# A change to a kernel

A Trainium2 kernel in raw Bass. Each change is traced through the code before it is run; then its result is given, and at the end why.

## The inputs

The reference program's inputs, by name, type and shape:

~~~text
L0_attn_x: float32 [2, 1024, 512]
L0_attn_Wq: float32 [512, 512]
L0_attn_Wk: float32 [512, 512]
L0_attn_Wv: float32 [512, 512]
L0_attn_Wg: float32 [512, 512]
L0_attn_Wo: float32 [512, 512]
L0_attn_gamma: float32 [512]
L0_attn_beta: float32 [512]
L0_ffn_base_w: float32 [512, 512]
L0_ffn_base_b: float32 [512]
L0_ffn_router_w: float32 [8, 512]
L0_ffn_router_b: float32 [8]
L0_ffn_lora_A: float32 [8, 512, 16]
L0_ffn_lora_B: float32 [8, 16, 512]
L1_attn_Wq: float32 [512, 512]
L1_attn_Wk: float32 [512, 512]
L1_attn_Wv: float32 [512, 512]
L1_attn_Wo: float32 [512, 512]
L1_attn_Wbeta: float32 [512, 16]
L1_attn_ln_w: float32 [16, 32]
L1_attn_ln_b: float32 [16, 32]
L1_attn_Wg1: float32 [512, 32]
L1_attn_Wg2: float32 [32, 512]
L1_attn_norm_w: float32 [512]
L1_ffn_gate_weight: float32 [16, 512]
L1_ffn_e_score_correction_bias: float32 [16]
L1_ffn_gate_proj: float32 [16, 352, 512]
L1_ffn_up_proj: float32 [16, 352, 512]
L1_ffn_down_proj: float32 [16, 512, 352]
L1_ffn_shared_gate_w: float32 [704, 512]
L1_ffn_shared_up_w: float32 [704, 512]
L1_ffn_shared_down_w: float32 [512, 704]
~~~

## The kernel

This version passes the check below. Parts that the changes do not touch are left out, as marked.

~~~python
from contextlib import ExitStack
import numpy as np
import concourse.bass as bass
from concourse import mybir
ALU = mybir.AluOpType
ACT = mybir.ActivationFunctionType
F32 = mybir.dt.float32
F32R = mybir.dt.float32r
U32 = mybir.dt.uint32
AX = mybir.AxisListType.X
P = 128
B, L, D, H = 2, 1024, 512, 16
DH = D // H
KC = D // P
NT = L // P
HG = P // DH
SUB = 32
NSUB = P // SUB
EXPERTS, RANK = 8, 16
FULL_RATE = 256
TTT = 16
NCH = P // TTT
MOE_E, MOE_I, MOE_G, TOP = 16, 352, 4, 6
NS = 2
SLOTS = 2 * P
FULL = (B * L * TOP + MOE_E * (SLOTS - 1)) // SLOTS
PAIRS = (FULL + 2) // 2
TILES = 2 * PAIRS + 2
# ... lines 29 to 32 left out
        self.sem, self.per = nc.alloc_semaphore(name=name), per
# ... lines 34 to 39 left out
class Phase:
    def __init__(self, nc, name):
        self.nc, self.name, self.counters, self.stack = nc, name, [], ExitStack()
    def counter(self, name, per=1):
# ... lines 44 to 46 left out
    def counters_of_two(self, name, per=1):
        return [self.counter(f"{name}{b}", per) for b in range(2)]
    def sb(self, name, shape, dt=F32):
        return self.stack.enter_context(self.nc.sbuf_tensor(f"{self.name}_{name}", shape, dt))
    def sb2(self, name, shape, dt=F32):
        return [self.sb(f"{name}{b}", shape, dt) for b in range(2)]
# ... lines 53 to 59 left out
def exact3(pe, out, hi, lo, whi, wlo, start=True, stop=True, n=KC):
    for c in range(n):
        pe.matmul(out, hi(c), whi(c), start=start and c == 0, stop=False, skip_group_check=True)
        pe.matmul(out, lo(c), whi(c), start=False, stop=False, skip_group_check=True)
        last = pe.matmul(out, hi(c), wlo(c), start=False, stop=stop and c == n - 1, skip_group_check=True)
# ... lines 65 to 98 left out
class Norm:
# ... lines 100 to 113 left out
    def guesses(self, nc, act, i):
# ... lines 115 to 117 left out
        nc.scalar.activation(self.w[:, 2:3], self.w[:, 1:2], ACT.Exp, scale=-0.5).then_inc(self.guess.sem, 1)
# ... lines 119 to 136 left out
class RowNorm:
# ... lines 138 to 148 left out
    def guesses(self, act, n):
        act.wait_ge(self.var, n + 1)
        self.log.step(act, self.nc.scalar.activation(self.w[:, 1:2], self.w[:, 0:1], ACT.Ln))
        self.nc.scalar.activation(self.w[:, 2:3], self.w[:, 1:2], ACT.Exp, scale=-0.5).then_inc(self.guess, 1)
# ... lines 153 to 160 left out
def gated_recurrence(nc, K, bank, a):
# ... lines 162 to 166 left out
    wl = {n: top.enter_context(nc.sbuf_tensor(f"gla_{n}_lo", [P, KC, D], F32R)) for n in names}
    stage = [top.enter_context(nc.sbuf_tensor(f"gla_stage{k}", [P, KC, D], F32)) for k in range(NSTAGE)]
    ph = Phase(nc, "gla")
    PJ, BK = bank[0:4], bank[4:8]
# ... lines 171 to 177 stand in the diff
    xTh, xTl = ph.sb2("xTh", [P, KC, P], F32R), ph.sb2("xTl", [P, KC, P], F32R)
# ... lines 179 to 192 stand in the diff
    flat = "p c t -> p (c t)"
    chunks = "p (c n) -> p c n"
    az_done = Chain(nc, "gla_az")
    def rows(name, n):
        return a[name][n * P:(n + 1) * P, :]
    with nc.Block() as block:
        @block.sync
        def _(sp):
# ... lines 201 to 213 left out
                sp.wait_ge(s["x1"], n + 1)
                sp.dma_start(rows("x1", n), x1[n % 2][:]).then_inc(x1_out[n % 2], 16)
            weight(0)
            columns(0)
# ... lines 218 to 224 stand in the diff
            weight(4)
            residual(0)
            residual(1)
            columns(2)
# ... lines 229 to 231 left out
                store(n)
                if n + 2 < N:
                    residual(n + 2)
            for b in range(2):
# ... lines 236 to 269 stand in the diff
            nc.scalar.preload_act_table_set("natural_log_exp_and_others")
            def lead_weight(k):
                act.wait_ge(w_in[k % NSTAGE], 16 * (k // NSTAGE + 1))
                src = stage[k % NSTAGE]
# ... lines 274 to 280 stand in the diff
            def lead_x(n):
                act.wait_ge(xT_in[n % 2], 16 * (n // 2 + 1))
                if n >= 2:
                    act.wait_ge(s["k"], n - 1)
                nc.scalar.copy(xTh[n % 2][:], xT[n % 2][:]).then_inc(s["xh"], 1)
            def gate(n):
# ... lines 287 to 290 left out
                az_done.step(act, nc.scalar.activation(az[:], az[:], ACT.Exp, scale=-1.0))
                nc.scalar.activation(az[:], az[:], ACT.Ln, bias=1.0).then_inc(az_done.sem, 1)
                az_done.count += 1
            def values(n):
# ... lines 295 to 297 left out
                nc.scalar.copy(V[n % 2][:], PJ[1][:]).then_inc(s["V"], 1)
            def grown(n):
                act.wait_ge(s["R"], n + 1)
                if n:
                    act.wait_ge(s["Qr"], n)
                nc.scalar.activation(eR[:], BK[0][:], ACT.Exp).then_inc(s["eR"], 1)
            def shrunk(n):
                if n:
                    act.wait_ge(s["Kr"], n)
                nc.scalar.activation(enR[:], BK[0][:], ACT.Exp, scale=-1.0).then_inc(s["enR"], 1)
                if n:
                    act.wait_ge(s["Sh"], (NSUB + 1) * n)
                nc.scalar.activation(decay[:].rearrange("p c n -> p (c n)"), BK[1][:, 0:KC * (NSUB + 1)],
                                     ACT.Exp).then_inc(s["decay"], 1)
            def turned(n):
                act.wait_ge(s["QTp"], n + 1)
                if n:
                    act.wait_ge(s["y"], n)
                nc.scalar.copy(QT[:].rearrange(flat), PJ[2][:]).then_inc(s["QT"], 1)
                act.wait_ge(s["KTp"], n + 1)
                nc.scalar.copy(KT[:].rearrange(flat), PJ[3][:]).then_inc(s["KT"], 1)
            def lead_y(n):
                act.wait_ge(s["yTp"], n + 1)
                if n:
                    act.wait_ge(s["o"], n)
                nc.scalar.copy(yTh[:].rearrange(flat), YT[:]).then_inc(s["yTh"], 1)
            lead_weight(0)
            lead_x(0)
# ... lines 326 to 331 left out
            for n in range(N + 1):
# ... lines 333 to 341 left out
                    gate(n + 1)
                    values(n + 1)
                if n == 0:
                    act.wait_ge(s["shift_p"], 1)
                    nc.scalar.copy(shift[:], BK[3][:]).then_inc(s["shift"], 1)
                if n < N:
                    turned(n)
                if n + 2 < N:
                    lead_x(n + 2)
                if n:
                    nx.guesses(act, n - 1)
        @block.vector
        def _(dve):
            def trail_weight(k):
                dve.wait_ge(s["wh"], k + 1)
                dve.wait_ge(w_in[k % NSTAGE], 16 * (k // NSTAGE + 1))
                src, name = stage[k % NSTAGE], names[k]
# ... lines 359 to 365 stand in the diff
                last.then_inc(s["wl"], 1)
            def trail_x(n):
                dve.wait_ge(s["xh"], n + 1)
                dve.wait_ge(xT_in[n % 2], 16 * (n // 2 + 1))
                nc.vector.tensor_tensor(xTl[n % 2][:], xT[n % 2][:], xTh[n % 2][:].bitcast(F32), ALU.subtract).then_inc(s["xl"], 1)
            def gate(n):
                dve.wait_ge(az_done.sem, 3 * (n + 1))
                if n:
                    dve.wait_ge(s["R"], n)
                nc.vector.scalar_tensor_tensor(g[:], PJ[0][:], 0.0, az[:], ALU.min, ALU.subtract).then_inc(s["g"], 1)
            def decayed(n):
                dve.wait_ge(s["q"], n + 1)
                dve.wait_ge(s["eR"], n + 1)
                nc.vector.scalar_tensor_tensor(Qr[:], PJ[2][:], float(DH) ** -0.5, eR[:], ALU.mult, ALU.mult).then_inc(s["Qr"], 1)
# ... lines 380 to 399 stand in the diff
                ny.newton(dve, n)
                if n:
                    dve.wait_ge(s["yTp"], n)
                ny.apply(yn[:], Y[:]).then_inc(s["yn"], 1)
# ... lines 404 to 424 left out
            for n in range(N + 1):
                if n:
                    y_normed(n - 1)
                if n < N:
                    decayed(n)
                if n:
                    trail_y(n - 1)
# ... lines 432 to 438 stand in the diff
                    trail_x(n + 2)
                if n < N:
                    masked(n)
                if n:
                    x_normed(n - 1)
        @block.tensor
        def _(pe):
            def project(n, m):
                name, made = (("Wg", "z"), ("Wv", "v"), ("Wq", "q"), ("Wk", "k"))[m]
                b = n % 2
                exact3(pe, PJ[m][:], lambda c: xTh[b][:, c, :], lambda c: xTl[b][:, c, :],
                       lambda c: wh[name][:, c, :], lambda c: wl[name][:, c, :]).then_inc(s[made], 1)
# ... lines 451 to 457 stand in the diff
                                     start=True, stop=True, skip_group_check=True)
                last.then_inc(s["R"], 1)
            def key_values(n):
                pe.wait_ge(s["V"], n + 1)
                pe.wait_ge(s["Kr"], n + 1)
                pe.wait_ge(s["enR"], n + 1)
                pe.wait_ge(s["decay"], n + 1)
                if n:
                    pe.wait_ge(s["yTl"], n)
# ... lines 467 to 475 stand in the diff
                for src, dst, made in ((Qr, PJ[2], "QTp"), (Kr, PJ[3], "KTp")):
                    for c in range(KC):
                        last = pe.transpose(dst[:, c * P:(c + 1) * P], src[:, c * P:(c + 1) * P], ident[:])
                    last.then_inc(s[made], 1)
            def scores(n):
                pe.wait_ge(s["QT"], n + 1)
                pe.wait_ge(s["KT"], n + 1)
                pe.wait_ge(s["kvm"], NSUB * (n + 1))
# ... lines 484 to 505 stand in the diff
                for c in range(KC):
                    last = pe.transpose(YT[:, c * P:(c + 1) * P], yn[:, c * P:(c + 1) * P], ident[:])
                last.then_inc(s["yTp"], 1)
            def out_proj(n):
                pe.wait_ge(s["yTl"], n + 1)
                if n + 1 < N:
                    pe.wait_ge(s["kvm"], NSUB * (n + 1) + 1)
                exact3(pe, OUT[:], lambda c: yTh[:, c, :], lambda c: yTl[:, c, :],
                       lambda c: wh["Wo"][:, c, :], lambda c: wl["Wo"][:, c, :]).then_inc(s["o"], 1)
            def beta_shift():
                pe.wait_ge(s["beta_all"], 1)
                pe.wait_ge(w_in[4 % NSTAGE], 16 * (4 // NSTAGE + 1))
                for c in range(KC):
                    last = pe.matmul(BK[3][:], beta_all[:, c, :], stage[4 % NSTAGE][:, c, :], start=(c == 0), stop=(c == KC - 1))
# ... lines 520 to 524 left out
            for n in range(N + 1):
# ... lines 526 to 535 left out
                if more:
                    pe.wait_ge(s["V"], n + 1)
                    project(n + 1, 1)
                if n < N:
                    key_values(n)
# ... lines 541 to 545 left out
                if more:
                    pe.wait_ge(s["QT"], n + 1)
# ... lines 548 to 557 left out
def by_chunk(t):
    return t.rearrange("p (g j d) -> p g j d", g=KC, j=HG)
def heads_of(t):
    return t.rearrange("p (h d) -> p h d", h=H)
def lora_and_projections(nc, K, bank, a):
# ... lines 563 to 570 left out
    ph = Phase(nc, "ffn")
    bk = [bank[0:4], bank[4:8]]
    ident = ph.sb("ident", [P, P])
# ... lines 574 to 576 left out
    x1, xb = ph.sb2("x1", [P, D]), ph.sb2("xb", [P, D])
    xh, xl = ph.sb2("xh", [P, KC, P], F32R), ph.sb2("xl", [P, KC, P], F32R)
    lg, top8 = ph.sb2("lg", [P, EXPERTS]), ph.sb2("top8", [P, 8])
    idx, idf = ph.sb2("idx", [P, 8], U32), ph.sb2("idf", [P, 8])
    mask, ex, tot, neg = ph.sb2("mask", [P, EXPERTS]), ph.sb2("ex", [P, EXPERTS]), ph.sb2("tot", [P, 2]), ph.sb2("neg", [P, 1])
    mid, mh, ml = ph.sb2("mid", [P, P]), ph.sb2("mh", [P, P], F32R), ph.sb2("ml", [P, P], F32R)
    x2 = ph.sb2("x2", [P, D])
    q3, kn, sq, sg = ph.sb2("q3", [P, D]), ph.sb2("kn", [P, D]), ph.sb2("sq", [P, D]), ph.sb2("sg", [P, D])
    qe, one = ph.sb2("qe", [P, D]), ph.sb("one", [P, 1])
    kw = ph.sb2("kw", [P, 6, H])
    te = ph.sb2("te", [P, HG, KC, DH + 1])
    w_all, b_all, tm = ph.sb("w_all", [P, D]), ph.sb("b_all", [P, D]), ph.sb2("tm", [P, HG, KC])
    g1, g1T = ph.sb2("g1", [P, DH]), ph.sb2("g1T", [DH, P])
    qT, kT = ph.sb2("qT", [P, NCH, KC, HG, TTT]), ph.sb2("kT", [P, NCH, KC, HG, TTT])
    kk, own = ph.sb2("kk", [P, D]), ph.sb("own", [P, HG])
    def spread(dst, src):
        for j in range(HG):
            last = nc.scalar.activation(dst[:, :, :, j].rearrange("p n g t -> p g n t"), src[:].rearrange("p (g n t) -> p g n t", g=KC, t=TTT),
                                        ACT.Copy, scale=own[:, j:j + 1])
        return last
    s = {}
    for n, per in [("x1_in", 16), ("xb", 1), ("x1T", 1), ("x1h", 1), ("x1l", 1), ("lm", 1), ("lg", 1), ("top", 1),
                   ("idx", 1), ("idf", 1), ("m1", 1), ("mask", 1), ("neg", 1), ("ex", 1), ("em", 1), ("tot", 1), ("inv", 1),
                   ("gate", 1), ("mid", 1), ("midT", 1), ("mh", 1), ("ml", 1), ("ffn", 1), ("r", 1), ("x2", 1),
                   ("x2T", 1), ("x2h", 1), ("x2l", 1), ("bg", 1), ("q", 1), ("k", 1), ("v", 1), ("q3", 1), ("eta", 1),
                   ("sq", 1), ("ss", 1), ("kn1", 1), ("kn2", 1), ("kn3", 1), ("kn4", 1), ("m1b", 1), ("m2b", 1), ("kr", 1), ("kn", 1), ("te", 1), ("tb", 1), ("tw", 1), ("ts", 1), ("tm", 1), ("tc", 1),
                   ("eta2", 1), ("qTp", 1), ("kTp", 1), ("qT", 1), ("kT", 1), ("g1", 1), ("g1Tp", 1), ("g1T", 1), ("gt", 1), ("sg", 1),
# ... lines 604 to 607 left out
    consts = ph.counter("consts", 16 * 8)
    ones_made = ph.counter("ones", 1)
    with nc.Block() as block:
# ... lines 611 to 613 left out
        def _(sp):
            for t, src in ((ident, K["ident"]), (base_b, a["base_b"]), (router_b, a["router_b"]), (order, K["order"]),
                           (wg2, a["Wg2"]), (w_all, a["w_all"]), (b_all, a["b_all"]), (own, K["own"])):
                sp.dma_start(t[:], src).then_inc(consts.sem, 16)
# ... lines 618 to 621 left out
            def store(b, i):
# ... lines 623 to 627 left out
                by_step = a["kk"][bass.ds((i * 2 + (b - 2)) * HG * TTT, HG * TTT), :].rearrange("(j t) (n e) -> j n t e", j=HG, n=NCH)
                for j in range(HG):
# ... lines 630 to 647 left out
        def _(pool):
# ... lines 649 to 651 left out
            pool.wait_ge(consts.sem, consts.now(1))
# ... lines 653 to 662 left out
            def goals(b, i):
                pool.wait_ge(s["te"][b].sem, s["te"][b].now(i))
                body = te[b][:, :, :, 0:DH]
                nc.gpsimd.tensor_tensor(body, b_all[:].rearrange("p (j g d) -> p j g d", j=HG, g=KC), body, ALU.subtract).then_inc(s["tb"][b].sem, 1)
                pool.wait_ge(s["tb"][b].sem, s["tb"][b].now(i))
                nc.gpsimd.tensor_tensor(body, body, w_all[:].rearrange("p (j g d) -> p j g d", j=HG, g=KC), ALU.mult).then_inc(s["tw"][b].sem, 1)
            def centred(b, i):
                pool.wait_ge(s["tm"][b].sem, s["tm"][b].now(i))
                body = te[b][:, :, :, 0:DH]
                nc.gpsimd.tensor_tensor(body, body, tm[b][:].unsqueeze(3).to_broadcast([P, HG, KC, DH]), ALU.subtract).then_inc(s["tc"][b].sem, 1)
# ... lines 673 to 686 left out
        def _(act):
            act.wait_ge(consts.sem, consts.now(1))
# ... lines 689 to 708 left out
            def keys_root(b, i):
# ... lines 710 to 712 left out
                nc.scalar.activation(kw[b][:, 2], kw[b][:, 1], ACT.Exp, scale=-0.5).then_inc(s["kn3"][b].sem, 1)
            def sigmoid(b, i, dst, src, e, log, made):
                nc.scalar.activation(dst[:], src, ACT.Exp, scale=-1.0).then_inc(s[e][b].sem, 1)
                act.wait_ge(s[e][b].sem, s[e][b].now(i))
                nc.scalar.activation(dst[:], dst[:], ACT.Ln, bias=one[:, 0:1]).then_inc(s[log][b].sem, 1)
                act.wait_ge(s[log][b].sem, s[log][b].now(i))
                nc.scalar.activation(dst[:], dst[:], ACT.Exp, scale=-1.0).then_inc(s[made][b].sem, 1)
            def gate_inputs(b, i):
                nc.scalar.activation(kw[b][:, 5], bk[b][1][:, 0:H], ACT.Exp, scale=-1.0).then_inc(s["eta_e"][b].sem, 1)
# ... lines 722 to 724 left out
            def turned(b, i, more):
# ... lines 726 to 730 left out
                nc.scalar.copy(kk[b][:].rearrange("p (j g d) -> p g j d", j=HG, d=DH), by_chunk(kn[b][:])).then_inc(s["kk"][b].sem, 1)
# ... lines 732 to 763 left out
        def _(dve):
            dve.wait_ge(consts.sem, consts.now(1))
# ... lines 766 to 772 left out
            def route(b, i):
# ... lines 774 to 787 left out
                nc.vector.tensor_tensor(mid[b][:].rearrange("p (e r) -> p e r", e=EXPERTS),
                                        bk[b][1][:, 0:P].rearrange("p (e r) -> p e r", e=EXPERTS),
                                        ex[b][:].unsqueeze(2).to_broadcast([P, EXPERTS, RANK]), ALU.mult).then_inc(s["mid"][b].sem, 1)
# ... lines 791 to 863 left out
        def _(pe):
            pe.wait_ge(consts.sem, consts.now(1))
# ... lines 866 to 879 left out
            def lora_lead(b, i):
                pe.wait_ge(s["mid"][b].sem, s["mid"][b].now(i))
                pe.wait_ge(s["g1T"][b].sem, s["g1T"][b].last(i))
                pe.transpose(bk[b][3][:, 0:P], mid[b][:], ident[:]).then_inc(s["midT"][b].sem, 1)
# ... lines 884 to 892 left out
            def turns(b, i, more):
                pe.wait_ge(s["g1"][b].sem, s["g1"][b].now(i))
                pe.wait_ge(s["kn"][b].sem, s["kn"][b].now(i))
                pe.transpose(bk[b][3][0:DH, 0:P], g1[b][:], ident[:]).then_inc(s["g1Tp"][b].sem, 1)
# ... lines 897 to 935 left out
def ttt_recurrence(nc, K, bank, a):
    ST, NI = NCH, NT
    STEPS, HALF = ST * NI, ST // 2
    ph = Phase(nc, "ttt")
# ... lines 940 to 946 left out
    KQ = ph.sb2("KQ", [P, 2, B, ST, G, R64])
# ... lines 948 to 969 left out
    with nc.Block() as block:
        @block.sync
        def _(sp):
            for t, src in ((tri, K["tri"]), (seq, K["seq"]), (w_row, a["ln_w"])):
                sp.dma_start(t[:] if len(t.shape) < 3 else t[:].rearrange("p g d -> p (g d)"), src).then_inc(s["consts"], 16)
            def load(i):
# ... lines 976 to 979 left out
                for k, name in enumerate(("ks", "qs")):
                    for b in range(B):
                        dst = KQ[f][:, k, b].rearrange("p n g t -> p (n g t)")
                        sp.dma_start(dst, rows(name, i)[b * P:(b + 1) * P, :]).then_inc(in_KQ[f], 16)
# ... lines 984 to 994 left out
            def store(i):
                sp.wait_ge(s["qh"], ST * (i + 1))
                for b in range(B):
                    dst = rows("qh", i)[b * P:(b + 1) * P, :].rearrange("(n t) (j e) -> j t n e", t=TTT, j=HG)
                    for j in range(HG):
                        r = slice(b * R64 + j * TTT, b * R64 + (j + 1) * TTT)
                        sp.dma_start(dst[j], qh[i % 2][r].rearrange("t n g e -> t n (g e)")).then_inc(qh_out[i % 2], 16)
# ... lines 1002 to 1015 left out
        def _(act):
            nc.scalar.preload_act_table_set("sqrt_and_others")
            def deviation(n):
# ... lines 1019 to 1023 left out
                nc.scalar.activation(m[:, 2], m[:, 1], ACT.Sqrt, scale=1.0 / DH, bias=eps[:, 0:1]).then_inc(s["sd"], 1)
# ... lines 1025 to 1048 left out
        def _(dve):
            nc.vector.memset(eps[:], 1e-6).then_inc(s["eps"], 1)
            dve.wait_ge(s["consts"], 16 * 3)
# ... lines 1052 to 1055 left out
            for n in range(STEPS):
# ... lines 1057 to 1092 left out
                if n + 1 < STEPS:
                    nc.vector.tensor_tensor(ub[:], u[:].unsqueeze(2).to_broadcast([P, G, B, DH]),
                                            seq[:].unsqueeze(1).unsqueeze(3).to_broadcast([P, G, B, DH]), ALU.mult).then_inc(s["ub"], 1)
                dve.wait_ge(s["A"], n + 1)
                nc.vector.tensor_tensor(am[:], bA[:, 0:G * R64].rearrange("p (g n) -> p g n", g=G),
                                        tri[:].unsqueeze(1).to_broadcast([P, G, R64]), ALU.mult).then_inc(s["am"], 1)
        @block.tensor
        def _(pe):
# ... lines 1101 to 1127 left out
            pe.matmul(bS[:, 0:2 * P], zero[:, 0:P], zero[:], start=True, stop=False, skip_group_check=True).then_inc(s["s0"], 1)
# ... lines 1129 to 1131 left out
            pe.matmul(bH[0][:, 0:P], zero[:, 0:P], zero[:, 0:P], start=False, stop=True, skip_group_check=True).then_inc(s["KH"], 1)
# ... lines 1133 to 1164 left out
def attention_output(nc, K, bank, a):
# ... lines 1166 to 1169 left out
    ph = Phase(nc, "out")
    bk = [bank[0:4], bank[4:8]]
    ident = ph.sb("ident", [P, P])
# ... lines 1173 to 1182 left out
    for n, per in [("in", 16 * 3), ("x2_in", 16), ("s1", 1), ("xc", 1), ("sq", 1), ("s2", 1), ("sd", 1), ("rs", 1), ("hat", 1), ("ow", 1), ("wg", 1),
                   ("qb", 1), ("qg", 1), ("og", 1), ("sq2", 1), ("s3", 1), ("sd2", 1), ("rs2", 1), ("o5", 1), ("oTp", 1), ("oT", 1), ("oh", 1), ("ol", 1),
                   ("o", 1), ("r", 1), ("st", 1), ("mv", 1), ("sd3", 1), ("rs3", 1), ("x3", 1), ("x3Tp", 1), ("x3T", 1), ("stored", 32)]:
        s[n] = ph.counters_of_two(n, per)
    consts = ph.counter("consts", 16 * 4)
# ... lines 1188 to 1196 left out
    with nc.Block() as block:
        @block.sync
        def _(sp):
            for dst, src in ((ident, K["ident"]), (w_all, a["w_all"]), (b_all, a["b_all"]), (norm_w, a["norm_w"])):
                sp.dma_start(dst[:], src).then_inc(consts.sem, 16)
# ... lines 1202 to 1226 left out
        def _(pool):
# ... lines 1228 to 1230 left out
            pool.wait_ge(consts.sem, consts.now(1))
# ... lines 1232 to 1246 left out
        def _(act):
            act.wait_ge(consts.sem, consts.now(1))
# ... lines 1249 to 1252 left out
            def root(b, i, col, got, made):
                act.wait_ge(s[got][b].sem, s[got][b].now(i))
                nc.scalar.activation(w[b][:, col + 1], w[b][:, col], ACT.Sqrt, scale=1.0 / DH, bias=eps6[:, 0:1]).then_inc(s[made][b].sem, 1)
            def scaled(b, i):
                act.wait_ge(s["oTp"][b].sem, s["oTp"][b].now(i))
                for c in range(KC):
                    last = nc.scalar.activation(oT[b][:, c * P:(c + 1) * P], bk[b][0][:, c * P:(c + 1) * P], ACT.Identity,
                                                scale=norm_w[:, c:c + 1])
                last.then_inc(s["oT"][b].sem, 1)
# ... lines 1262 to 1287 left out
        def _(dve):
            dve.wait_ge(consts.sem, consts.now(1))
# ... lines 1290 to 1347 left out
        def _(pe):
            pe.wait_ge(consts.sem, consts.now(1))
# ... lines 1350 to 1366 left out
class Routing:
    def __init__(self, nc, ph, dve, bank, w6, slot6, expert_row):
        N = B * NT
        self.nc, self.dve, self.bank, self.w6, self.slot6, self.expert_row = nc, dve, bank, w6, slot6, expert_row
# ... lines 1371 to 1373 left out
        self.filled, self.tiles = ph.sb("filled", [P, N * P // SLOTS]), ph.sb("tiles", [P, TILES])
# ... lines 1375 to 1381 left out
        self.slot_f, self.of_tile, self.row = ph.sb("slot_f", [P, N, TOP]), ph.sb("of_tile", [P, TILES]), ph.sb("row", [P, TILES])
        self.scored, self.chain, self.chosen, self.counted, self.counts_read, self.placed = (
            nc.alloc_semaphore(name=f"route_{n}") for n in ("scored", "chain", "chosen", "counted", "counts_read", "placed"))
# ... lines 1385 to 1456 left out
        earlier = self.view(self.c2, B * NT, MOE_E)
# ... lines 1458 to 1488 left out
        nc, a1, row, of_tile = self.nc, self.view(self.c1, TILES, MOE_E), self.row, self.of_tile
# ... lines 1490 to 1498 left out
def shared_experts(nc, K, bank, a, acc, w6, slot6, x_row, y_row, expert_row, xh, xl):
    N, NB = B * NT, 4
    TB = N * P // NB
    ph = Phase(nc, "moe")
    GU, DN = 2 * KC * MOE_I, 3 * D
# ... lines 1504 to 1508 left out
    before, ones = ph.sb("before", [P, P]), ph.sb("ones", [P, P])
    ident, pair, table = ph.sb("ident", [P, P]), ph.sb("pair", [P, N, TOP, 2]), ph.sb("table", [TILES, SLOTS, 2])
# ... lines 1511 to 1514 left out
    gate_in, consts, freed, lead, trail, logits_made, logits_out, logits_turned, given, listed, turned, rows_made = (
        nc.alloc_semaphore(name=f"slots_{n}") for n in
        ("gate_in", "consts", "freed", "lead", "trail", "logits_made", "logits_out", "logits_turned", "given", "listed", "turned", "rows_made"))
    with nc.Block() as block:
# ... lines 1519 to 1533 left out
        def _(pool):
            ph.credit(pool)
            pool.wait_ge(freed, 16)
            pool.wait_ge(consts, 16 * 11)
# ... lines 1538 to 1549 left out
        def _(act):
            for dst, src in ((ident, K["ident"]), (routing.bias, a["gate_b"]), (routing.low4, K["low4"]),
                             (routing.low16, K["low16"]), (before, K["before"]), (ones, K["ones"]), (routing.order, K["order"]),
                             (routing.token, K["token"]), (routing.filled, K["filled"]), (routing.tiles, K["tiles"])):
                act.dma_start(dst[:], src).then_inc(consts, 16)
            act.dma_start(pair[:].rearrange("p n j k -> p (n j k)"), K["pair"]).then_inc(consts, 16)
            act.dma_start(acc[:], a["x3"].rearrange("(n p) d -> p n d", p=P)).then_inc(s["acc_in"].sem, 16)
            act.dma_start(a["slots"], K["free"]).then_inc(freed, 16)
# ... lines 1558 to 1583 left out
        def _(dve):
# ... lines 1585 to 1617 left out
            dve.wait_ge(consts, 16 * 11)
# ... lines 1619 to 1638 left out
        def _(pe):
# ... lines 1640 to 1672 left out
            pe.wait_ge(consts, 16 * 11)
# ... lines 1674 to 1685 left out
    nc.clear_and_free_semaphores([gate_in, consts, freed, lead, trail, logits_made, logits_out, logits_turned, given, listed, turned, rows_made,
                                  *routing.semaphores()])
    ph.end()
def routed_experts(nc, K, bank, a, x_row, y_row, expert_row):
    ph = Phase(nc, "routed")
    GU, DN, NR = 2 * KC * MOE_I, 3 * D, (MOE_E + NS) * P
# ... lines 1692 to 1694 left out
    x, xh, xl = ph.sb2("x", [P, 2, D]), ph.sb2("xh", [P, KC, SLOTS], F32R), ph.sb2("xl", [P, KC, SLOTS], F32R)
    ih, il = ph.sb2("ih", [P, 3, SLOTS], F32R), ph.sb2("il", [P, 3, SLOTS], F32R)
    sil = ph.sb2("sil", [P, SLOTS])
    y = ph.sb2("y", [P, 2, D])
    zero, ident = ph.sb("zero", [P, DN]), ph.sb("ident", [P, P])
    xi, yi, wi = ph.sb2("xi", [P, 2], U32), ph.sb2("yi", [P, 2], U32), ph.sb2("wi", [P, 1], U32)
# ... lines 1701 to 1705 left out
    asked, consts, zeroed = (nc.alloc_semaphore(name=f"routed_{n}") for n in ("asked", "consts", "zeroed"))
    with nc.Block() as block:
        @block.sync
        def _(sp):
            sp.dma_start(ident[:], K["ident"]).then_inc(consts, 16)
        @block.gpsimd
        def _(pool):
# ... lines 1713 to 1716 left out
            def weights(dst, src, q, landed):
                nc.gpsimd.indirect_dma_start(dst[q][:], None, a[src], bass.IndirectOffsetOnAxis(ap=wi[q][:], axis=0),
# ... lines 1719 to 1723 left out
            pool.wait_ge(zeroed, 6)
# ... lines 1725 to 1728 left out
            pool.wait_ge(zeroed, 13)
# ... lines 1730 to 1784 left out
        def _(dve):
            def turned_trail(q, done):
                for k in range(2):
                    c = slice(2 * k, 2 * k + 2)
# ... lines 1789 to 1791 left out
            for q in range(2):
                nc.vector.tensor_copy(xi[q][:], x_row[:, :, q]).then_inc(zeroed, 1)
                nc.vector.tensor_copy(wi[q][:], expert_row[:, q:q + 1]).then_inc(zeroed, 1)
                nc.vector.tensor_copy(yi[q][:], y_row[:, :, 0]).then_inc(zeroed, 1)
            nc.vector.memset(zero[:], 0.0).then_inc(zeroed, 1)
            dve.wait_ge(zeroed, 7)
            for dst in (dnh[1], dnl[1], ih[1], il[1]):
                nc.vector.tensor_copy(dst[:].rearrange("p c n -> p (c n)"), zero[:, 0:3 * dst.shape[2]]).then_inc(zeroed, 1)
            for q in range(2):
                nc.vector.tensor_copy(y[q][:].rearrange("p h d -> p (h d)"), zero[:, 0:2 * D]).then_inc(zeroed, 1)
# ... lines 1802 to 1832 left out
        def _(pe):
            def turn(q):
                for c in range(KC):
                    for h in range(2):
                        o = (c % 2) * SLOTS + h * P
                        last = pe.transpose(t_bank[c // 2][:, o:o + P], x[q][:, h, c * P:(c + 1) * P], ident[:])
                last.then_inc(s["turned"].sem, 1)
            pe.wait_ge(consts, 16)
            pe.wait_ge(zeroed, 13)
            pe.wait_ge(x_in[0], 32)
            turn(0)
            with pe.Fori(1, PAIRS + 1) as i:
                for r in range(2):
# ... lines 1846 to 1858 left out
                    for h in range(2):
                        pe.wait_ge(s["y"].sem, s["y"].part(i, 2 * r + h - 1))
                        t = slice(h * P, (h + 1) * P)
# ... lines 1862 to 1865 left out
    nc.clear_and_free_semaphores([*x_in, *gu_in, *dn_in, *y_out, asked, consts, zeroed])
    ph.end()
def experts(nc, K, bank, a):
# ... lines 1869 to 1876 left out
    columns = ExitStack()
# ... lines 1878 to 1881 left out
    shared_experts(nc, K, bank, a, acc, w6, slot6, x_row, y_row, expert_row, xh, xl)
    columns.close()
    routed_experts(nc, K, bank, a, x_row, y_row, expert_row)
    ph = Phase(nc, "last")
# ... lines 1886 to 1888 left out
    added, stats, aggr, root, negated, centred, inv, done, stored = (
        nc.alloc_semaphore(name=f"last_{n}") for n in ("added", "stats", "aggr", "root", "negated", "centred", "inv", "done", "stored"))
    y_in = [nc.alloc_semaphore(name=f"last_y_in{k}") for k in range(4)]
    with nc.Block() as block:
# ... lines 1893 to 1923 left out
        def _(act):
# ... lines 1925 to 1930 left out
            def normed(m):
# ... lines 1932 to 1935 left out
                for n in (2 * m, 2 * m + 1):
                    act.wait_ge(centred, n + 1)
                    nc.scalar.activation(acc[:, n], acc[:, n], ACT.Copy, scale=rs[:, 1, n:n + 1]).then_inc(done, 1)
# ... lines 1939 to 1952 left out
def shape_constants():
    N = B * NT
    tok = np.arange(P)
    sub, mid = tok // SUB, (tok // SUB) * SUB + SUB // 2 - 1
    src, dst = tok[:, None], tok[None, :]
    same = sub[:, None] == sub[None, :]
    m = mid[None, :]
    cum = same * (((src > m) & (src <= dst)) * 1.0 - ((src > dst) & (src <= m)) * 1.0)
    edges = [-1, *(np.arange(NSUB) * SUB + SUB // 2 - 1), P - 1]
    sel = np.stack([(tok > lo) & (tok <= hi) for lo, hi in zip(edges[:-1], edges[1:])], 1)
    return {
# ... lines 1964 to 1970 stand in the diff
        "low16": np.broadcast_to(np.tri(MOE_E, k=-1).reshape(1, -1), (P, MOE_E ** 2)),
        "own": tok[:, None] // DH == np.arange(HG)[None, :],
        "order": np.broadcast_to(np.arange(EXPERTS), (P, EXPERTS)),
        "before": src < dst,
        "ones": np.ones((P, P)),
        "token": tok[:, None],
        "filled": np.broadcast_to(np.arange(B * L // SLOTS) * SLOTS, (P, B * L // SLOTS)),
        "tiles": np.broadcast_to(np.arange(TILES), (P, TILES)),
# ... lines 1979 to 1985 stand in the diff
    return np.ascontiguousarray(w.reshape(n, P, -1).transpose(1, 0, 2).reshape(P, -1))
def layout(x):
    x = {k: np.asarray(v) for k, v in x.items()}
    tok = x["L0_attn_x"].reshape(B, NT, P, D).transpose(1, 0, 2, 3)
    a = {"x": tok.reshape(-1, D)}
    a["xT"] = tok.reshape(NT, B, P, KC, P).transpose(0, 1, 4, 3, 2).reshape(-1, D)
    for n in ("Wq", "Wk", "Wv", "Wg", "Wo"):
        a[n] = by_feature(x[f"L0_attn_{n}"].T)
    for n in ("gamma", "beta"):
        a[n] = x[f"L0_attn_{n}"].reshape(KC, P).T
    def on_all(v):
        return np.broadcast_to(v, (P, v.size))
    a["base"] = by_feature(x["L0_ffn_base_w"].T)
    a["base_b"], a["router_b"] = on_all(x["L0_ffn_base_b"]), on_all(x["L0_ffn_router_b"])
    ar = np.concatenate([x["L0_ffn_lora_A"].transpose(1, 0, 2).reshape(D, -1), x["L0_ffn_router_w"].T], 1)
    a["AR"] = by_feature(np.pad(ar, ((0, 0), (0, FULL_RATE - ar.shape[1]))))
# ... lines 2002 to 2005 left out
    a["BG"] = by_feature(np.concatenate([x["L1_attn_Wbeta"], x["L1_attn_Wg1"]], 1))
    a["Wg2"] = x["L1_attn_Wg2"]
    for n in ("ln_w", "ln_b"):
        v = x[f"L1_attn_{n}"].reshape(KC, HG, DH).transpose(1, 0, 2).reshape(1, HG, 1, KC * DH)
        a[n] = np.broadcast_to(v, (B, HG, TTT, KC * DH)).reshape(P, KC * DH)
    for n in ("w", "b"):
        a[n + "_all"] = on_all(x["L1_attn_ln_" + n].reshape(KC, HG, DH).transpose(1, 0, 2).reshape(-1))
    a["gate_w"], a["gate_b"] = by_feature(x["L1_ffn_gate_weight"].T), on_all(x["L1_ffn_e_score_correction_bias"])
    f = "L1_ffn_"
    gu = [np.concatenate([x[f + n], x[f + "shared_" + m].reshape(2, MOE_I, D)]) for n, m in (("gate_proj", "gate_w"), ("up_proj", "up_w"))]
    gu = np.stack(gu, 1).reshape(-1, 2, MOE_I, KC, P)
    a["GU"] = gu.transpose(0, 4, 1, 3, 2).reshape(-1, 2 * KC * MOE_I)
    dn = np.concatenate([x[f + "down_proj"], x[f + "shared_down_w"].reshape(D, 2, MOE_I).transpose(1, 0, 2)]).transpose(0, 2, 1)
    dn = np.pad(dn, ((0, 0), (0, 3 * P - MOE_I), (0, 0))).reshape(-1, 3, P, D)
    a["DN"] = dn.transpose(0, 2, 1, 3).reshape(-1, 3 * D)
    a["norm_w"] = x["L1_attn_norm_w"].reshape(KC, P).T
    a = {k: np.ascontiguousarray(v) for k, v in a.items()}
    a.update({k: np.ascontiguousarray(v.astype(np.float32)) for k, v in shape_constants().items()})
    return a
def build(nc, a, out):
    N = B * L
    for name, cols in (("x1", D), ("x2", D), ("q3", D), ("qs", HG * D), ("ks", HG * D), ("te", H * (DH + 1)), ("sg", D), ("qh", D),
                       ("x3", D), ("x3T", D)):
        a[name] = nc.dram_tensor(f"mid_{name}", (N, cols), F32).ap()
    a["kk"] = nc.dram_tensor("mid_kk", (B * NT * HG * TTT, NCH * P), F32).ap()
# ... lines 2031 to 2033 left out
    with ExitStack() as ctx:
        bank = [ctx.enter_context(nc.psum_tensor(f"bank{k}", [P, D], F32)) for k in range(8)]
# ... lines 2036 to 2050 left out
~~~

## The check

Each version is built for the chip and then run in the instruction-level simulator with its race detector on. The run must end, and the outputs must be finite and agree with the reference within bounds. A version can fail by a data race, a semaphore race, a deadlock, NaN or inf, wrong values, a read of memory that it has not written, or a refusal by the build. The simulator fills memory that was never written with NaN and refuses most reads of bytes that still belong to an earlier tile. The race detector takes semaphore waits and drains, with what follows from them, as order. Queue order serves between TensorE's matmuls and transposes, except in the row-tile case below; on another engine it does not order a compute instruction's write after an earlier compute instruction's read, whatever the distance. It also counts as data races, when nothing orders them, two engines on one PSUM bank and 32-partition quadrant, reads included; two matmuls from different row tiles of one tiling mode into one bank and quadrant; and two Pool instructions in which different Q7 cores both read or both write the same 16 partitions, the cores being counted from each operand's start partition. A wait on an engine's compute instruction covers its earlier compute instructions. Most reads of SBUF or PSUM bytes last written under another tensor's name are refused, padding included.

## Change 1, to the kernel above

~~~diff
--- before.py
+++ after.py
@@ -171,7 +171,7 @@
     Y, YT, OUT = BK[2], BK[3], BK[0]
     MASKS = (2, 0, 1, 3)
     ident, cum, sel = ph.sb("ident", [P, P]), ph.sb("cum", [P, P]), ph.sb("sel", [P, NSUB + 1])
-    causal, heads = ph.sb("causal", [P, P]), ph.sb("heads", [P, P])
+    causal = ph.sb("causal", [P, SUB])
     gamma, beta = ph.sb("gamma", [P, KC]), ph.sb("beta", [P, KC])
     beta_all, shift = ph.sb("beta_all", [P, KC, P]), ph.sb("shift", [P, D])
     xT, xt = ph.sb2("xT", [P, KC, P]), ph.sb2("xt", [P, D])
@@ -179,14 +179,14 @@
     az, g, eR, enR = ph.sb("az", [P, D]), ph.sb("g", [P, D]), ph.sb("eR", [P, D]), ph.sb("enR", [P, D])
     V, Qr, Kr = ph.sb2("V", [P, D]), ph.sb("Qr", [P, D]), ph.sb("Kr", [P, D])
     QT, KT = ph.sb("QT", [P, KC, P]), ph.sb("KT", [P, KC, P])
-    Am, kvm, Sh = ph.sb("Am", [P, HG, KC, P]), ph.sb("kvm", [P, NSUB, KC, P]), ph.sb("Sh", [P, NSUB, KC, P])
-    carry, decay = ph.sb2("carry", [P, KC, P]), ph.sb("decay", [P, KC, NSUB + 1])
+    Am, kvm, Sh = ph.sb("Am", [P, HG, KC, SUB]), ph.sb("kvm", [P, NSUB, KC, DH]), ph.sb("Sh", [P, NSUB, KC, DH])
+    carry, decay = ph.sb("carry", [P, KC, DH]), ph.sb("decay", [P, KC, NSUB + 1])
     yn, yTh, yTl = ph.sb("yn", [P, D]), ph.sb("yTh", [P, KC, P], F32R), ph.sb("yTl", [P, KC, P], F32R)
     r, x1 = ph.sb("r", [P, D]), ph.sb2("x1", [P, D])
     ny, nx = RowNorm(nc, ph, "gla_ny", 1e-5), RowNorm(nc, ph, "gla_nx", 1e-5)
     s = {n: nc.alloc_semaphore(name=f"gla_{n}") for n in (
         "consts", "wh", "wl", "beta_all", "shift_p", "shift", "zeroed", "xh", "xl", "xb", "z", "v", "q", "k",
-        "g", "R", "eR", "enR", "decay", "V", "Qr", "Kr", "QTp", "KTp", "QT", "KT", "kv", "kvm", "sum", "Sh", "A", "Am",
+        "g", "R", "eR", "enR", "decay", "V", "Qr", "Kr", "QTp", "KTp", "QT", "KT", "kv", "kvm", "Sh", "A", "Am",
         "y", "yn", "yTp", "yTh", "yTl", "o", "r", "x1")}
     w_in = [nc.alloc_semaphore(name=f"gla_w_in{k}") for k in range(NSTAGE)]
     xT_in, xt_in, x1_out = ([nc.alloc_semaphore(name=f"gla_{n}{b}") for b in range(2)] for n in ("xT_in", "xt_in", "x1_out"))
@@ -218,7 +218,7 @@
             weight(1)
             weight(2)
             for t, src in ((cum, K["cum"]), (sel, K["sel"]), (gamma, a["gamma"]), (beta, a["beta"]),
-                           (ident, K["ident"]), (causal, K["causal"]), (heads, K["heads"])):
+                           (ident, K["ident"]), (causal, K["causal"])):
                 sp.dma_start(t[:], src).then_inc(s["consts"], 16)
             columns(1)
             weight(3)
@@ -236,34 +236,18 @@
                 sp.wait_ge(x1_out[b], 16 * (N // 2))
         @block.gpsimd
         def _(pool):
-            for b in range(2):
-                nc.gpsimd.memset(carry[b][:], 0.0).then_inc(s["zeroed"], 1)
+            nc.gpsimd.memset(beta_all[:], 0.0).then_inc(s["zeroed"], 1)
+            nc.gpsimd.memset(carry[:], 0.0).then_inc(s["zeroed"], 1)
             pool.wait_ge(s["zeroed"], 2)
-            pool.wait_ge(s["consts"], 16 * 7)
-            nc.gpsimd.tensor_tensor(beta_all[:], carry[0][:], beta[:].unsqueeze(2).to_broadcast([P, KC, P]),
+            pool.wait_ge(s["consts"], 16 * 6)
+            nc.gpsimd.tensor_tensor(beta_all[:], beta_all[:], beta[:].unsqueeze(2).to_broadcast([P, KC, P]),
                                     ALU.add).then_inc(s["beta_all"], 1)
             def with_shift(n):
                 if n == 0:
                     pool.wait_ge(s["shift"], 1)
                 pool.wait_ge(xt_in[n % 2], 16 * (n // 2 + 1))
                 nc.gpsimd.tensor_tensor(xt[n % 2][:], xt[n % 2][:], shift[:], ALU.add).then_inc(s["xb"], 1)
-            def states(n):
-                b, first = n % 2, (NSUB + 1) * n
-                def scaled(out, in_, c):
-                    nc.gpsimd.tensor_tensor(out, in_, decay[:, :, c:c + 1].to_broadcast([P, KC, P]), ALU.mult).then_inc(s["Sh"], 1)
-                pool.wait_ge(s["decay"], n + 1)
-                if n:
-                    pool.wait_ge(s["y"], n)
-                    pool.wait_ge(s["Sh"], first)
-                scaled(Sh[:, 0], carry[b][:], 0)
-                for c in range(NSUB):
-                    pool.wait_ge(s["Sh"], first + c + 1)
-                    pool.wait_ge(s["kvm"], NSUB * n + c + 1)
-                    nc.gpsimd.tensor_tensor(kvm[:, c], kvm[:, c], Sh[:, c], ALU.add).then_inc(s["sum"], 1)
-                    pool.wait_ge(s["sum"], NSUB * n + c + 1)
-                    scaled(Sh[:, c + 1] if c < NSUB - 1 else carry[b][:], kvm[:, c], c + 1)
             for n in range(N):
-                states(n)
                 with_shift(n)
         @block.scalar
         def _(act):
@@ -274,7 +258,7 @@
                 if names[k] != "Wo":
                     nc.scalar.copy(wh[names[k]][:], src[:]).then_inc(s["wh"], 1)
                     return
-                act.wait_ge(s["consts"], 16 * 7)
+                act.wait_ge(s["consts"], 16 * 6)
                 for c in range(KC):
                     last = nc.scalar.activation(wh["Wo"][:, c, :], src[:, c, :], ACT.Copy, scale=gamma[:, c:c + 1])
                 last.then_inc(s["wh"], 1)
@@ -359,7 +343,7 @@
                 if name != "Wo":
                     nc.vector.tensor_tensor(wl[name][:], src[:], wh[name][:].bitcast(F32), ALU.subtract).then_inc(s["wl"], 1)
                     return
-                dve.wait_ge(s["consts"], 16 * 7)
+                dve.wait_ge(s["consts"], 16 * 6)
                 for c in range(KC):
                     last = nc.vector.scalar_tensor_tensor(wl[name][:, c, :], src[:, c, :], gamma[:, c:c + 1],
                                                           wh[name][:, c, :].bitcast(F32), ALU.mult, ALU.subtract)
@@ -380,20 +364,30 @@
                 dve.wait_ge(s["k"], n + 1)
                 dve.wait_ge(s["enR"], n + 1)
                 nc.vector.tensor_tensor(Kr[:], PJ[3][:], enR[:], ALU.mult).then_inc(s["Kr"], 1)
-            def key_values(n):
+            def states(n):
+                def scaled(out, in_, c):
+                    nc.vector.tensor_tensor(out, in_, decay[:, :, c:c + 1].to_broadcast([P, KC, DH]), ALU.mult).then_inc(s["Sh"], 1)
+                first = (NSUB + 1) * n
+                dve.wait_ge(s["decay"], n + 1)
+                if n == 0:
+                    dve.wait_ge(s["zeroed"], 2)
+                else:
+                    dve.wait_ge(s["y"], n)
+                    dve.wait_ge(s["Sh"], first)
+                scaled(Sh[:, 0], carry[:], 0)
                 dve.wait_ge(s["kv"], n + 1)
                 for c in range(NSUB):
-                    if n:
-                        dve.wait_ge(s["Sh"], (NSUB + 1) * (n - 1) + c + 2)
-                    nc.vector.tensor_tensor(kvm[:, c], BK[c][:].rearrange(chunks, c=KC),
-                                            heads[:].unsqueeze(1).to_broadcast([P, KC, P]), ALU.mult).then_inc(s["kvm"], 1)
+                    dve.wait_ge(s["Sh"], first + c + 1)
+                    nc.vector.tensor_tensor(kvm[:, c], BK[c][:, 0:KC * DH].rearrange(chunks, c=KC), Sh[:, c], ALU.add).then_inc(s["kvm"], 1)
+                    dve.wait_ge(s["kvm"], NSUB * n + c + 1)
+                    scaled(Sh[:, c + 1] if c < NSUB - 1 else carry[:], kvm[:, c], c + 1)
             def masked(n):
                 dve.wait_ge(s["A"], n + 1)
                 if n:
                     dve.wait_ge(s["y"], n)
                 for j in MASKS:
-                    nc.vector.tensor_tensor(Am[:, j], BK[j][:].rearrange(chunks, c=KC),
-                                            causal[:].unsqueeze(1).to_broadcast([P, KC, P]), ALU.mult).then_inc(s["Am"], 1)
+                    nc.vector.tensor_tensor(Am[:, j], BK[j][:, 0:KC * SUB].rearrange(chunks, c=KC),
+                                            causal[:].unsqueeze(1).to_broadcast([P, KC, SUB]), ALU.mult).then_inc(s["Am"], 1)
             def y_normed(n):
                 dve.wait_ge(s["y"], n + 1)
                 ny.stats(dve, Y[:])
@@ -432,7 +426,7 @@
                 if n + 1 < N:
                     gate(n + 1)
                 if n < N:
-                    key_values(n)
+                    states(n)
                 if n:
                     x_stats(n - 1)
                 if n + 2 < N:
@@ -451,7 +445,7 @@
             def log_decays(n):
                 pe.wait_ge(s["g"], n + 1)
                 if n == 0:
-                    pe.wait_ge(s["consts"], 16 * 7)
+                    pe.wait_ge(s["consts"], 16 * 6)
                 pe.matmul(BK[0][:], cum[:], g[:], start=True, stop=True)
                 for c in range(KC):
                     last = pe.matmul(BK[1][:, c * (NSUB + 1):(c + 1) * (NSUB + 1)], g[:, c * P:(c + 1) * P], sel[:],
@@ -467,9 +461,11 @@
                 else:
                     pe.wait_ge(s["shift"], 1)
                 for m in range(KC):
-                    for c in range(NSUB):
-                        last = pe.matmul(BK[c][:, m * P:(m + 1) * P], Kr[c * SUB:(c + 1) * SUB, m * P:(m + 1) * P],
-                                         V[n % 2][c * SUB:(c + 1) * SUB, m * P:(m + 1) * P], start=True, stop=True, skip_group_check=True)
+                    for turn_ in range(NSUB):
+                        for j in range(HG):
+                            c, h = (j + turn_) % NSUB, slice((m * HG + j) * DH, (m * HG + j + 1) * DH)
+                            last = pe.matmul(BK[c][j * DH:(j + 1) * DH, m * DH:(m + 1) * DH], Kr[c * SUB:(c + 1) * SUB, h],
+                                             V[n % 2][c * SUB:(c + 1) * SUB, h], start=True, stop=True, skip_group_check=True)
                 last.then_inc(s["kv"], 1)
             def turn(n):
                 pe.wait_ge(s["Qr"], n + 1)
@@ -484,22 +480,29 @@
                 if n:
                     pe.wait_ge(s["r"], n)
                 for m in range(KC):
-                    for j in range(HG):
-                        last = pe.matmul(BK[j][:, m * P:(m + 1) * P], KT[j * DH:(j + 1) * DH, m, :], QT[j * DH:(j + 1) * DH, m, :],
-                                         start=True, stop=True, skip_group_check=True)
+                    for turn_ in range(NSUB):
+                        for j in range(HG):
+                            t = slice((j + turn_) % NSUB * SUB, ((j + turn_) % NSUB + 1) * SUB)
+                            last = pe.matmul(BK[j][t, m * SUB:(m + 1) * SUB], KT[j * DH:(j + 1) * DH, m, t], QT[j * DH:(j + 1) * DH, m, t],
+                                             start=True, stop=True, skip_group_check=True)
                 last.then_inc(s["A"], 1)
             def outputs(n):
                 for k, j in enumerate(MASKS):
                     pe.wait_ge(s["Am"], HG * n + k + 1)
                     for m in range(KC):
                         h = m * HG + j
-                        pe.matmul(Y[:, h * DH:(h + 1) * DH], Am[:, j, m, :], V[n % 2][:, h * DH:(h + 1) * DH],
-                                  start=(k == 0 and m == 0), stop=False, skip_group_check=True)
+                        for c in range(NSUB):
+                            t = slice(c * SUB, (c + 1) * SUB)
+                            pe.matmul(Y[t, h * DH:(h + 1) * DH], Am[t, j, m, :], V[n % 2][t, h * DH:(h + 1) * DH],
+                                      start=(k == 0 and m == 0), stop=False, skip_group_check=True)
                 pe.wait_ge(s["Sh"], (NSUB + 1) * n + NSUB)
                 for m in range(KC):
-                    for c in range(NSUB):
-                        last = pe.matmul(Y[c * SUB:(c + 1) * SUB, m * P:(m + 1) * P], QT[:, m, c * SUB:(c + 1) * SUB], Sh[:, c, m, :],
-                                         start=False, stop=(m == KC - 1), skip_group_check=True)
+                    for turn_ in range(NSUB):
+                        for j in range(HG):
+                            c, h = (j + turn_) % NSUB, m * HG + j
+                            t, d = slice(c * SUB, (c + 1) * SUB), slice(j * DH, (j + 1) * DH)
+                            last = pe.matmul(Y[t, h * DH:(h + 1) * DH], QT[d, m, t], Sh[d, c, m, :],
+                                             start=False, stop=(m == KC - 1), skip_group_check=True)
                 last.then_inc(s["y"], 1)
             def turn_y(n):
                 pe.wait_ge(s["yn"], n + 1)
@@ -1964,7 +1967,7 @@
         "ident": np.eye(P),
         "cum": cum,
         "sel": sel,
-        "causal": same & (src <= dst),
+        "causal": tok[:, None] % SUB <= np.arange(SUB)[None, :],
         "tri": ((tok[:, None] // TTT) % HG == tok[None, :HG * TTT] // TTT) & (tok[:, None] % TTT <= tok[None, :HG * TTT] % TTT),
         "seq": tok[:, None] // (HG * TTT) == np.arange(2)[None, :],
         "low4": np.broadcast_to(np.tri(MOE_G, k=-1).reshape(1, -1), (P, MOE_G ** 2)),
@@ -1979,7 +1982,6 @@
         "pair": np.stack(np.broadcast_arrays((np.arange(N)[None, :] * P + tok[:, None])[:, :, None],
                                              ((np.arange(N)[None, :] * P + tok[:, None]) * TOP)[:, :, None] + np.arange(TOP)), 3).reshape(P, -1),
         "free": np.stack(np.broadcast_arrays(0, NOWHERE + np.arange(TILES * SLOTS)), 1),
-        "heads": (tok[:, None] // DH) == (tok[None, :] // DH),
     }
 def by_feature(w):
     n = w.shape[0] // P
~~~

### Trace

1. Hunks in order.
- `causal` shrinks to [P, SUB]; `heads` goes.
- `Am`, `kvm`, `Sh` shrink in the last dim to 32; the `carry` pair becomes one [P, KC, 32]; semaphore `sum` goes.
- The consts list loses `heads`.
- Pool: memsets `beta_all` and `carry`, adds `beta` in place, loses `states`.
- The consts waits in Activation, Vector and PE go from 7 to 6 times 16.
- Vector: `states` replaces `key_values`; `masked` reads 128 columns of each bank.
- PE `key_values`, `scores` and `outputs` become 32x32 matmuls over `turn_` and `j`, into BK[0..3] and Y = BK[2].
- Constants: `causal` becomes `tok % SUB <= arange(SUB)`; `heads` goes.

2. Consts count. The list is cum, sel, gamma, beta, ident, causal: six DMAs, 96 in all, and every printed wait is `16 * 6`. The waits agree. The source of `causal` is [128, 32] and matches its tile. SBUF only shrinks.

3. Pool. `zeroed` takes two increments, and `pool.wait_ge(s["zeroed"], 2)` stands before the in-place add on `beta_all`. Each Q7 core stays on its own 16 partitions. `carry` is next touched by Vector, which waits `zeroed` 2 at n = 0. Whether a left-out line still names `sum` or `heads` cannot be seen; every printed use is gone.

4. Vector `states`, n = 0: `Sh[:, 0]` is made, Sh = 1. After kv 1, c = 0 waits Sh 1, writes kvm[0] (kvm 1), waits kvm 1, writes Sh[1] (Sh 2). At c = 3, Sh is 4 before, kvm becomes 4, then `carry` is written and Sh = 5. The earlier read of `carry` by the first `scaled` is covered by the wait for Sh 1.
For n = 1, `wait Sh 5` covers the write of `carry` and all earlier reads of kvm, and `wait y 1` covers PE's reads of Sh. At n = 7, first = 35 and the last value is 40. Activation's rewrite of `decay` waits `(NSUB + 1) * n`, which covers all five reads. The same-engine hazards close with real waits.

5. Could moving the states onto Vector deadlock? `states(n)` needs `decay` n+1, y n and kv n+1. Vector has already passed y n in `y_normed(n-1)`, and `trail_y(n-1)` stands before `states(n)`, so PE's `yTl` n for `key_values(n)` can be met. `scores(n)` needs kvm 4(n+1), which arrives after kv. `out_proj(n)` needs kvm 4(n+1)+1, the first increment of the next `states`, which marks BK[0] as read. No cycle shows in these lines.

6. PE `key_values`, m = 0. At turn_ 0, j = 0..3 give c = 0, 1, 2, 3. Operands lie on partitions 32c, so the row tile is c; the output is BK[c] at quadrant j. At turn_ 1, j = 0 gives c = 1: row tile 1, BK[1], quadrant 0. Does any bank see two row tiles? Bank c is always written from row tile c, so it does not. All 16 (c, j) pairs for each m fill [128, 32], and four values of m fill the 128 columns that Vector reads. Each `start=True` clears bits but no data, and no group continues, so the values stand.

7. PE `scores`: operands at `j * DH`, row tile j, bank BK[j], quadrant (j + turn_) % 4. Bank j again sees only row tile j. The result is [s in chunk, t in chunk], and `causal` keeps s % 32 <= t. The Vector read of 0:128 is fully written.

8. `outputs`, first part. Y is BK[2]. The first wait is `Am` 4n+1, and MASKS starts with 2, so BK[2] has been read out before Y is written. For c = 0..3 the operands `Am[t, ...]` and `V[t, ...]` lie on quadrant c, so row tile c writes Y at quadrant c. With k = 0 and m = 0, each c has `start=True` and clears its own quadrant. After that, each column is overwritten by its first matmul. Within this part, quadrant c sees one row tile.

9. `outputs`, second part. Operands are `QT[d, m, t]` and `Sh[d, c, m, :]` with d = 32j, so the row tile is j; the output is `Y[t, ...]` with quadrant c = (j + turn_) % 4, always in BK[2].
For m = 0 and turn_ 0 the pairs (row tile, quadrant) are (0,0), (1,1), (2,2), (3,3), which match the first part. At turn_ 1 they are (0,1), (1,2), (2,3), (3,0). Quadrant 1 of BK[2] has just been written by row tile 1, and now row tile 0 writes it. At turn_ 3, j = 1 gives quadrant 0 from row tile 1.

10. Does anything order these? The only wait nearby is `pe.wait_ge(s["Sh"], (NSUB + 1) * n + NSUB)`. It is before the loops and follows Vector's work, not the matmuls of the first part. Inside the loops there is neither a wait nor an increment until `last.then_inc(s["y"], 1)`. The rotation by `turn_` merely puts neighbouring instructions on different quadrants. Queue order does not serve across row tiles, and the Trainium skill's PSUM page says that different row tiles may not access one bank at once and that software must synchronise them; two such writes into one bank and quadrant raised the collision error.
The bytes overlap too: for m = 0, turn_ 1, j = 0, h = 0, `Y[32:64, 0:32]` was written in the first part from row tile 1 by `Am[32:64, 0, 0, :]`, and is now accumulated from row tile 0.
Both sides are K = 32, M = 32, one tiling mode. The old code read all 128 partitions of `QT` and `Sh`, so it had no such separate row tiles here.

11. Values, briefly. `Sh[32j + d, c, m, e]` holds the state of head m*4 + j, decayed per feature by `decay[:, m, c]`, and `carry` continues it. The arithmetic is that of the block diagonal with the zero blocks left out. Shapes in `to_broadcast([P, KC, DH])` match their outputs, and each Vector add has only one PSUM input.

12. Weighing. Counts, waits, shapes and values hold in the printed lines, and `key_values` and `scores` keep each bank to one row tile. `outputs` does not: from the first trip, row tiles 0 to 3 all write each quadrant of BK[2] with nothing between them. That is a matter of structure rather than timing, so the forecast is a data race in PSUM on Y, met at n = 0.

Verdict before the run: it fails with a data race (chance of passing: 6 in 100).

### Result

The version failed with a data race.

~~~text
PsumBankConflict: PSUM bank conflict (core 0): PE WRITE(bank6) and the earlier PE WRITE(bank6) both use PSUM bank 6, partitions 32-63, and nothing orders them: the earlier instruction is PE instruction #307 and engine PE is only synchronized with PE instructions through #229. PSUM collision: two Tensor Engine matmuls from different row tiles (stationary operands at SBUF partitions 32 and 0, tiling mode 32x32) write the same PSUM bank quadrant (partitions 32-63 and 32-63) without ordering. The PE array runs different row tiles of one tiling mode concurrently; on trn2 this is NRT error 1004 (PSUM_COLLISION) at 4 or more fp32 columns per matmul and silently wrong sums at 1-2 columns.
Prior Instruction I-2317 :  PE Matmult out=[dt.float32@bank6_set+16416:[[512, 32], [1, 32]]] in=[dt.float32@gla_Sh_set+16512:[[512, 32], [1, 32]], dt.float32@gla_QT_set+16416:[[512, 32], [1, 32]]] start_tensor_calc=False stop_tensor_calc=False tile_size=(32, 32) tile_position=(32, 32) 
Current Instruction I-2320 :  PE Matmult out=[dt.float32@bank6_set+16384:[[512, 32], [1, 32]]] in=[dt.float32@gla_Sh_set+128:[[512, 32], [1, 32]], dt.float32@gla_QT_set+32:[[512, 32], [1, 32]]] start_tensor_calc=False stop_tensor_calc=False tile_size=(32, 32) tile_position=(0, 32) 
~~~

## Trying a fix

Steps 9 and 10 found it: bank6 is Y. I-2317 is `turn_` 0, j = 1 (row tile 32); I-2320 is `turn_` 1, j = 0 (row tile 0), both on partitions 32-63. A repair must make PE wait for its own matmuls between turns; turn 0 matches the first part.

~~~diff
--- before.py
+++ after.py
@@ -188,5 +188,5 @@
         "consts", "wh", "wl", "beta_all", "shift_p", "shift", "zeroed", "xh", "xl", "xb", "z", "v", "q", "k",
         "g", "R", "eR", "enR", "decay", "V", "Qr", "Kr", "QTp", "KTp", "QT", "KT", "kv", "kvm", "Sh", "A", "Am",
-        "y", "yn", "yTp", "yTh", "yTl", "o", "r", "x1")}
+        "y", "yturn", "yn", "yTp", "yTh", "yTl", "o", "r", "x1")}
     w_in = [nc.alloc_semaphore(name=f"gla_w_in{k}") for k in range(NSTAGE)]
     xT_in, xt_in, x1_out = ([nc.alloc_semaphore(name=f"gla_{n}{b}") for b in range(2)] for n in ("xT_in", "xt_in", "x1_out"))
@@ -497,11 +497,15 @@
                                       start=(k == 0 and m == 0), stop=False, skip_group_check=True)
                 pe.wait_ge(s["Sh"], (NSUB + 1) * n + NSUB)
-                for m in range(KC):
-                    for turn_ in range(NSUB):
+                for turn_ in range(NSUB):
+                    if turn_:
+                        pe.wait_ge(s["yturn"], (NSUB - 1) * n + turn_)
+                    for m in range(KC):
                         for j in range(HG):
                             c, h = (j + turn_) % NSUB, m * HG + j
                             t, d = slice(c * SUB, (c + 1) * SUB), slice(j * DH, (j + 1) * DH)
                             last = pe.matmul(Y[t, h * DH:(h + 1) * DH], QT[d, m, t], Sh[d, c, m, :],
-                                             start=False, stop=(m == KC - 1), skip_group_check=True)
+                                             start=False, stop=(turn_ == NSUB - 1 and m == KC - 1), skip_group_check=True)
+                    if turn_ < NSUB - 1:
+                        last.then_inc(s["yturn"], 1)
                 last.then_inc(s["y"], 1)
             def turn_y(n):
~~~

With `turn_` outermost, each quadrant of Y sees one row tile per turn, and a wait on `yturn` separates the turns. It counts three per trip, 3n + 1 to 3n + 3. `yturn` takes the place of the removed `sum` in the semaphore total. The sums and the quadrant's first `start` are unchanged. The risks are a left-out line about `sum` or `heads`, or a second fault in the moved states; the printed waits there hold. Chance of passing: 87 in 100.

The patched version gave wrong values.

~~~text
output 0 (2, 1024, 512): relative error 2.331e-01 (under 2e-2 is asked for); farthest at (1, 128, 67): -0.7959291934967041 for 2.9090375900268555
~~~

### A second try, on top of the first

The run shows that the first fault is gone: the conflict is not reported, and wrong values that it hid now show. `layout` transposes `tok` to (NT, B, P, D), so consecutive tiles of `x` alternate between the two batches. The old `states(n)` took `b = n % 2` and kept `carry[b]` for each batch. The change merged the pair into one `carry`, so tile 1 starts from the state that batch 0 left at tile 0, and every later tile also mixes the sequences. The message's farthest element, (1, 128, 67), is the first token of batch 1's second tile, n = 3, which took its carry from n = 2 of batch 0. The repair tried here gives each batch its own [P, KC, DH] carry, zeroes both, raises both `zeroed` waits to 3, and reads and writes `carry[n % 2]`.

~~~diff
--- before.py
+++ after.py
@@ -181,5 +181,5 @@
     QT, KT = ph.sb("QT", [P, KC, P]), ph.sb("KT", [P, KC, P])
     Am, kvm, Sh = ph.sb("Am", [P, HG, KC, SUB]), ph.sb("kvm", [P, NSUB, KC, DH]), ph.sb("Sh", [P, NSUB, KC, DH])
-    carry, decay = ph.sb("carry", [P, KC, DH]), ph.sb("decay", [P, KC, NSUB + 1])
+    carry, decay = ph.sb2("carry", [P, KC, DH]), ph.sb("decay", [P, KC, NSUB + 1])
     yn, yTh, yTl = ph.sb("yn", [P, D]), ph.sb("yTh", [P, KC, P], F32R), ph.sb("yTl", [P, KC, P], F32R)
     r, x1 = ph.sb("r", [P, D]), ph.sb2("x1", [P, D])
@@ -238,6 +238,7 @@
         def _(pool):
             nc.gpsimd.memset(beta_all[:], 0.0).then_inc(s["zeroed"], 1)
-            nc.gpsimd.memset(carry[:], 0.0).then_inc(s["zeroed"], 1)
-            pool.wait_ge(s["zeroed"], 2)
+            for b in range(2):
+                nc.gpsimd.memset(carry[b][:], 0.0).then_inc(s["zeroed"], 1)
+            pool.wait_ge(s["zeroed"], 3)
             pool.wait_ge(s["consts"], 16 * 6)
             nc.gpsimd.tensor_tensor(beta_all[:], beta_all[:], beta[:].unsqueeze(2).to_broadcast([P, KC, P]),
@@ -371,9 +372,9 @@
                 dve.wait_ge(s["decay"], n + 1)
                 if n == 0:
-                    dve.wait_ge(s["zeroed"], 2)
+                    dve.wait_ge(s["zeroed"], 3)
                 else:
                     dve.wait_ge(s["y"], n)
                     dve.wait_ge(s["Sh"], first)
-                scaled(Sh[:, 0], carry[:], 0)
+                scaled(Sh[:, 0], carry[n % 2][:], 0)
                 dve.wait_ge(s["kv"], n + 1)
                 for c in range(NSUB):
@@ -381,5 +382,5 @@
                     nc.vector.tensor_tensor(kvm[:, c], BK[c][:, 0:KC * DH].rearrange(chunks, c=KC), Sh[:, c], ALU.add).then_inc(s["kvm"], 1)
                     dve.wait_ge(s["kvm"], NSUB * n + c + 1)
-                    scaled(Sh[:, c + 1] if c < NSUB - 1 else carry[:], kvm[:, c], c + 1)
+                    scaled(Sh[:, c + 1] if c < NSUB - 1 else carry[n % 2][:], kvm[:, c], c + 1)
             def masked(n):
                 dve.wait_ge(s["A"], n + 1)
~~~

Each batch again continues its own state, as before the change. Three memsets raise `zeroed` to 3, and the Vector wait at n = 0 covers both carries. The waits for `Sh` still order each carry's read before its rewrite. The second carry takes 512 bytes per partition, far less than the change freed. A further wrong value could come only from the 32x32 products, whose indices agree in the printed lines. Chance of passing: 93 in 100.

The patched version passed the check.

The runs confirm that the conflict went with the first patch and the wrong values with the second; the patched version was not run on a chip. It cures both faults and keeps the 32x32 form. It gives up overlap between turns: each wait holds every quadrant until the turn before has finished. Within a turn different row tiles still write Y's bank, each on its own quadrant; the check counts only a shared quadrant. The first try's "must make PE wait" is too strict: a separate bank for each row tile, summed afterwards, would also keep the writes apart. "could come only from the 32x32 products" is false: `causal` and `beta_all` changed too.

## Why change 1 failed

The rule that decides the race is in the message and on the Trainium skill's PSUM page: different row tiles of one tiling mode may not write one bank and quadrant without synchronisation, even at different columns. Before the change both parts of `outputs` contracted all 128 partitions, so neither had separate row tiles, and queue order served.

A chip would be harmed: the page measured error 1004 at four or more fp32 columns, and these matmuls have 32.

The second fault has its own rule: state that passes from one trip to a later one needs a buffer for each sequence that the loop interleaves. `carry[b]` gave that before the change. All accesses to the single `carry` were ordered, so neither the race detector nor a semaphore count could show the mix; only the comparison with the reference did.

The trace in hindsight. Steps 9 and 10 decided the race.

Step 11 is false in "`carry` continues it" and "The arithmetic is that of the block diagonal": `n % 2` was the batch, not a double buffer. Step 4 checked the order of the accesses to `carry` but not whose state it held. Step 12's "values hold" falls with step 11. The first run stopped at the race, so this fault showed only once the race was cured.

The first result did not settle steps 5 to 7. The patched version passed with the order of `states(n)` and the matmuls of `key_values` and `scores` unchanged, which bears those steps out. It also answers what step 3 left open: no left-out line that the build or the run meets needs `sum` or `heads`.

To carry over. When a K = 128 matmul is split into 32-row ones, tabulate row tile against bank and quadrant over every loop trip; rotating the order does not synchronise them. When a pair of buffers is merged, check whether its index was a batch index carrying state rather than a double buffer.
